# A change to a kernel

A Trainium2 kernel in raw Bass. Each change is traced through the code before it is run; then its result is given, and at the end why.

## The inputs

From the reference program:

~~~python
kernel_name = 'mk_gnn_resnorm_d2_gnn_r8_3ee653'
~~~

The reference program's inputs, by name, type and shape:

~~~text
x: float32 [6250, 64]
src: int32 [200000]
dst: int32 [200000]
edge_type_32: int32 [200000]
edge_weight: float32 [200000]
L0_gnn_weight: float32 [4, 64, 64]
L0_gnn_w_comp: float32 [32, 4]
L0_gnn_bias: float32 [64]
L1_gnn_W: float32 [64, 64]
L1_gnn_b: float32 [64]
~~~

## The kernel

This version passes the check below. Parts that the changes do not touch are left out, as marked.

~~~python
import concourse.bass as bass
from concourse import mybir
from contextlib import ExitStack
N = 6250
E = 200000
D = 64
R = 32
B = 4
P = 128
CH = 8
U = 3
WIN = 44
CHUNKS = -(-E // P)
ITERS = CHUNKS // (CH * U)
TAIL = CHUNKS - ITERS * CH * U
GROUPS = ITERS * U + 1
# ... lines 17 to 21 left out
TILES = -(-N // P)
WB = 107
NPAD = TILES * P + max(WIN, WB)
BATCH = 7
BATCHES = TILES // BATCH
HALF = B // 2
EXTRA = -(-N // WIN)
# ... lines 29 to 32 left out
DENSE_CHUNKS = ITERS * DENSE
# ... lines 34 to 36 left out
BLK = TILES * WB
KEYS = TILES * SPREAD
REACH = SPREAD - 1
OWN = SPREAD - 2
OVER = 4
# ... lines 42 to 46 left out
TURNED_AT = (11, 20, 29, 39, 48, 57)
FIRST_APPLIED = TURNED_AT[0]
# ... lines 49 to 54 left out
CHECKED_AT = TURNED_AT[-1]
OPEN = (8, 18, 27, 36, 46, 55)
QUOTA = {1: (1, 1, 1), 2: (1, 1, 1), 3: (2, 1, 2), 4: (2, 1, 2), 5: (3, 2, 3)}
SLOT = BATCH * P
UNIT = BATCH * WB
BANKS = 4
FETCHES = 4
FETCH_UNTIL = TURNED_AT[1] + 2
# ... lines 63 to 65 left out
def tiles_done(b):
    return BATCH * sum(at <= b for at in TURNED_AT)
def first_hots():
    found, unit = {}, 0
    for step in range(2, FIRST_STEPS):
        found[step] = list(range(unit, unit + (2 if step in TWO_HOTS else 1)))
        unit = found[step][-1] + 1
# ... lines 73 to 79 stand in the diff
        last = max([e for e in QUOTA if TURNED_AT[e] + 2 <= i], default=0)
        if last and i == TURNED_AT[last] + 2:
            for b in apart(range(OPEN[last])):
                entered = last == 1 or b >= OPEN[last - 1]
                first = tiles_done(b) // BATCH if entered else last
                waiting += [(b, k, entered and k == first and first > 0) for k in range(first, last + 1)]
        for s in range(U):
# ... lines 87 to 93 stand in the diff
VISITS, LEFT_OVER, REST = plan_visits()
UNITS = [unit for step in range(ITERS * U) for unit in VISITS[step]] + LEFT_OVER + REST
# ... lines 96 to 105 stand in the diff
EPS = 1e-5
TINY = 1.1754943508222875e-38
assert NORM_AFTER[-1] < len(REST)
assert sum(FETCHED_ROWS) == P and len(FETCHED) <= 32 and FETCHED[-1] < ITERS - 1
assert 0 < TAIL <= CH and TILES == BATCH * BATCHES and GROUPS <= 2 * P
assert len(TURNED_AT) == BATCHES - 1 and sum(n for _, n in KEY_PIECES) == ITERS
assert (B * SPREAD) <= LANE and TAIL <= QUAD and N - 1 + WB <= NPAD and UNIT + WB <= SLOT
LAST = N - (TILES - 1) * P
def gnn_two_layers(nc, x, src, dst, etype, eweight, w0, w_comp, bias0, w1, bias1, out):
# ... lines 115 to 122 left out
    table = nc.dram_tensor("x1_table", (TILES * P, D), f32, kind="Internal").ap()
    block_table = nc.dram_tensor("block_table", (ITERS * P, BLK), f32, kind="Internal").ap()
# ... lines 125 to 129 left out
    with ctx:
# ... lines 131 to 142 left out
        base_int = sb("base_int", [1, GROUPS], i32)
# ... lines 144 to 148 left out
        over_ok = sb("over_ok", [P, OVER])
        over_chunk = sb("over_chunk", [1, OVER], i32)
        over_node = sb("over_node", [1, OVER], i32)
        over_idx = sb("over_idx", [P, OVER], i32)
        over_weights = sb("over_weights", [P, OVER])
# ... lines 154 to 159 left out
        gathered_rows = sb("gathered_rows", [P, U, CH, D + 4])
        y_room = gathered_rows[:, 1, :, :].rearrange("p c f -> p (c f)")[:, 0:BATCH * D].rearrange("p (t f) -> p t f", f=D)
# ... lines 162 to 187 left out
        tail_factors = key_room[0][:, :, :].rearrange("p i j -> p (i j)")[:, 0:TAIL * WIN].rearrange("p (c w) -> p c w", w=WIN)
# ... lines 189 to 199 left out
        win_iota_sb = setup_words(WIN)
# ... lines 201 to 214 left out
        carry_hot = sb("carry_hot", [P, PAIRS, TILES, 2], bf16)
        factors_at = setup_at[0]
        hits_at = factors_at + 2 * CH * B * WIN
        assert hits_at + CH * WIN <= LO_WORDS + NODE_WORDS and KEY_WORDS * 3 >= CHUNKS + GROUPS
        factors = first_room[:, factors_at:hits_at].rearrange("p (q c b w) -> p q c b w", q=2, c=CH, b=B)
        hits = first_room[:, hits_at:hits_at + CH * WIN].rearrange("p (c w) -> p c w", w=WIN)
# ... lines 221 to 237 left out
        x_nodes = sb("x_nodes", [P, TILES, D + 1])
        room = sb("room", [P, 2 * BLK])
        edge_rows = room[:, 0:3 * BLOCKS * P].rearrange("p (a t e) -> p a t e", a=3, t=BLOCKS)
        blocks_out = room[:, :].rearrange("p (b h w) -> p b h w", b=2, h=TILES)
        h_nodes = room[:, 0:TILES * D].rearrange("p (t f) -> p t f", f=D)
        partials = sb("partials", [P, 2, WB])
        acc_room = sb("acc_room", [P, HALF * NPAD])
        acc0 = acc_room[:, 0:HALF * NPAD].rearrange("p (b n) -> p b n", b=HALF)
        acc1 = acc_room[:, 0:NPAD]
        plane = acc_room[:, NPAD:2 * NPAD]
# ... lines 248 to 253 stand in the diff
        for u, (b, k, with_partial) in enumerate(UNITS):
            if u < BEGUN[-1]:
                step = next(n for n in range(ITERS * U) if BEGUN[n + 1] > u)
                n_open = max(e for e in QUOTA if TURNED_AT[e] + 2 <= step // U) + 1
                v = u % n_open
            else:
                v = (u - BEGUN[-1]) % len(slots)
# ... lines 261 to 267 left out
        for u in range(BEGUN[-1]):
            freed = (TURNED_AT[slot_of[u]] + 1) * U + 1 if used_last[u] is None else step_of_unit[used_last[u]]
            loads_begun = max(loads_begun, freed + 1, step_of_unit[u] - 2, UNITS[u][0] * U + 3 * U)
# ... lines 271 to 279 left out
        inv_deg = sb("inv_deg", [P, TILES])
        has_deg = sb("has_deg", [P, TILES])
        types_ps = pb("types_ps", [P, 512])
        coefs_ps = pb("coefs_ps", [P, 512])
        turn_ps = [types_ps, coefs_ps]
        partial_ps = coefs_ps[:, 64:64 + WB]
        dve_ps = pb("dve_ps", [P, 512])
        type_of_row = dve_ps[:, 0:1]
        win_iota = dve_ps[:, R:R + WIN]
        key_words = dve_ps[:, R + WIN:R + WIN + KEYS]
# ... lines 290 to 295 left out
        sums_ps = [pb(f"sums_ps{s}", [P, 512]) for s in range(U)]
        node_ps = pb("node_ps", [P, 512])
        visit_ps = [coefs_ps[:, at:at + WB] for at in (176, 284, 392)]
        dense_ps = [pb("dense_ps", [P, 512]), node_ps, types_ps, sums_ps[2]]
# ... lines 300 to 305 stand in the diff
        dst_loaded = sem("dst_loaded")
        consts_ready = sem("consts_ready")
        pool_step = sem("pool_step")
        params_zeroed = sem("params_zeroed")
# ... lines 310 to 389 left out
        dense_summed = sem("dense_summed")
        chunk_copied = sem("chunk_copied")
        tail_zeroed = sem("tail_zeroed")
        blocks_stored = [sem(f"blocks_stored{r}") for r in range(2)]
        block_applied = sem("block_applied")
        partial_taken = sem("partial_taken")
        partials_stored = [sem(f"partials_stored{r}") for r in range(2)]
        tail_gathered = sem("tail_gathered")
        tail_weighed = sem("tail_weighed")
        unit_loaded = [sem(f"unit_loaded{v}") for v in range(len(slots))]
        unit_read = sem("unit_read")
        unit_added = sem("unit_added")
        tail_summed = sem("tail_summed")
        tail_added = sem("tail_added")
# ... lines 404 to 411 left out
        over_added = sem("over_added")
# ... lines 413 to 416 left out
        PER_PASS = [ITERS * WHOLE + (16 * TAIL if s == 0 else 0) for s in range(U)]
        FREE = 2 * U + 1
        FREE_BANKS = 3
        FREE_HOTS = DENSE
# ... lines 421 to 423 left out
        ALL_HOTS = DENSE_CHUNKS + FREE_HOTS
# ... lines 425 to 429 left out
        START_BANKS = [dense_ps[0][:, :], node_ps[:, :], parts_ps[:, :], window_ps[:, 400:512]]
        def slot_is_free(step):
            return step + FREE - (U - 1)
        def load_passes(engine):
            engine.wait_ge(passes_ready, 1)
            return engine.value_load(n_passes[0:1, 0:1], min_val=1, max_val=EXTRA + 1)
        def load_early(engine):
            engine.wait_ge(early_ready, 1)
            return engine.value_load(early_flag[0:1, 0:1], min_val=0, max_val=1)
        def turned_before(h):
            return sum(at < h for at in TURNED_AT)
# ... lines 441 to 444 left out
        def load_rows(queue, a):
# ... lines 446 to 449 left out
            for t0, t1 in zip(cuts, cuts[1:]):
                loaded = first_rows_loaded if (a, t0) == (SRC, 0) else rows_loaded[a]
                queue.dma_start(to[:, t0:t1, :], rows[t0 * P:t1 * P, :].rearrange("(t p) e -> p t e", p=P)).then_inc(loaded, 16)
            queue.wait_ge(room_zeroed, 1)
            for p0, p1 in even(LEFT):
                queue.dma_start(to[p0:p1, BLOCKS - 1, :], rows[whole + p0:whole + p1, :]).then_inc(rows_loaded[a], 16)
        def load_unit(queue, u):
            b, k, with_partial = UNITS[u]
            v = slot_of[u]
            if used_last[u] is not None:
# ... lines 460 to 467 stand in the diff
            if with_partial:
                queue.wait_ge(partials_stored[b % 2], 16 * (b // 2 + 1))
                queue.dma_start(unit_partial[v], partial_table[b * P:(b + 1) * P, :]).then_inc(unit_loaded[v], 16)
        @block.sync
        def _(sp):
# ... lines 473 to 493 left out
            sp.dma_start(x_nodes[:, 0:TILES - 1, 0:D], x[0:(TILES - 1) * P, :].rearrange("(t p) f -> p t f", p=P)).then_inc(x_loaded, 16)
            for p0, p1 in even(LAST):
                sp.dma_start(x_nodes[p0:p1, TILES - 1, 0:D], x[(TILES - 1) * P + p0:(TILES - 1) * P + p1, :]).then_inc(x_loaded, 16)
            for r in range(2):
                sp.sem_inc(blocks_stored[r], 16)
# ... lines 499 to 504 left out
            def fetch_rows(i):
# ... lines 506 to 512 left out
                for r in range(first, first + FETCHED_ROWS[v], REGISTERS):
                    end = min(r + REGISTERS, first + FETCHED_ROWS[v])
                    _, found = nc.values_load_multi_w_load_instructions(
                        listed_rows[n:n + 1, r:end], engines=[mybir.EngineType.SP], min_val=0, max_val=(N - 1) * D * 4,
                        skip_runtime_bounds_check_because="sources are rows of x, as the reference takes them")
                    for p, at in zip(range(r, end), found):
                        sp.dma_start(fetched_rows[p:p + 1, :].bitcast(u8), x_bytes[:, bass.ds(at, D * 4)]).then_inc(rows_fetched[n % 2], 16)
# ... lines 520 to 522 left out
            def load_types(k, i, r):
                sp.wait_ge(types_hot, (k * (ITERS + 1) + i) * U + 1)
                for c in range(4):
                    rows = whole_types[bass.ds(i, 1), :, c, :].rearrange("i q e -> (i q) e").unsqueeze(0).to_broadcast([R, QUARTERS, P])
                    sp.dma_start(type_rows[R * c:R * c + R, r, :, :], rows).then_inc(types_loaded[r], 16)
            def load_last_types(k, r):
                sp.wait_ge(types_hot, (k * (ITERS + 1) + ITERS) * U + 1)
                for c in range(TAIL):
                    sp.dma_start(type_rows[R * c:R * c + R, r, 0, :], last_types[c:c + 1, :].to_broadcast([R, P])).then_inc(types_loaded[r], 16)
                sp.sem_inc(types_loaded[r], TYPE_LOADS - 16 * TAIL)
            def store_block(b, h):
                done = tiles_done(h)
                sp.wait_ge(chunk_copied, b * DENSE + DENSE + FREE_BANKS)
                sp.dma_start(block_table[bass.ds(b * P, P), done * WB:BLK],
                             blocks_out[:, h % 2, done:TILES, :].rearrange("p h w -> p (h w)")).then_inc(blocks_stored[h % 2], 16)
            def store_partial(b, h):
                sp.wait_ge(partial_taken, b + 1)
                sp.dma_start(partial_table[bass.ds(b * P, P), :], partials[:, h % 2, :]).then_inc(partials_stored[h % 2], 16)
            with sp.If(early == 1):
# ... lines 542 to 549 left out
                for i in range(FIRST_REGULAR, ITERS):
                    if i < ITERS - 2:
                        load_types(0, i + 2, i % 2)
                    elif i == ITERS - 2:
                        load_last_types(0, i % 2)
                    fetch_rows(i)
# ... lines 556 to 562 stand in the diff
                for u in range(at, len(UNITS)):
                    load_unit(sp, u)
            with sp.If(early == 0):
                with sp.Fori(0, passes) as k:
                    for i in range(2):
# ... lines 568 to 575 left out
            sp.dma_start(out[(BATCHES - 1) * BATCH * P:(TILES - 1) * P, :].rearrange("(t p) f -> p t f", p=P),
                         h_nodes[:, (BATCHES - 1) * BATCH:TILES - 1, :]).then_inc(y_stored, 16)
            for p0, p1 in even(LAST):
                sp.dma_start(out[(TILES - 1) * P + p0:(TILES - 1) * P + p1, :], h_nodes[p0:p1, TILES - 1, :]).then_inc(y_stored, 16)
            sp.wait_ge(y_stored, 16 * (BATCHES + 2))
        @block.gpsimd
        def _(pool):
# ... lines 583 to 589 left out
            nc.gpsimd.iota(window_row[:, :, :], pattern=[[0, B], [1, WIN]], base=1, channel_multiplier=0,
                           allow_small_or_imprecise_dtypes=True).then_inc(row_counted, 1)
            nc.gpsimd.iota(places[:, 0, 0, :, :], pattern=[[SPREAD, B], [0, WIN]], base=0, channel_multiplier=0,
# ... lines 593 to 595 left out
            nc.gpsimd.iota(win_iota_sb[:, :], pattern=[[1, WIN]], base=0, channel_multiplier=0,
                           allow_small_or_imprecise_dtypes=True).then_inc(consts_ready, 1)
            nc.gpsimd.iota(win_steps, pattern=[[WIN, EXTRA]], base=WIN, channel_multiplier=0,
# ... lines 599 to 601 left out
            nc.gpsimd.memset(gathered_rows[:, :, :, D:D + 1], 1.0).then_inc(consts_ready, 1)
            nc.gpsimd.iota(key_iota_f, pattern=[[1, KEYS], [0, 2]], base=0, channel_multiplier=0,
                           allow_small_or_imprecise_dtypes=True).then_inc(consts_ready, 1)
            def gather_group(step, s, chunks, rows):
                pool.wait_ge(idx_ready, step + 1)
                pool.sem_inc(gathers_begun, 1)
                for j in range(chunks):
                    pool.indirect_dma_start(gathered_rows[:, s, j, 0:D], None, rows,
                                            bass.IndirectOffsetOnAxis(ap=idx[:, s, j:j + 1], axis=0)
# ... lines 611 to 660 left out
            with pool.If(early == 1):
                pool.wait_ge(blocks_stored[0], 16 * ((ITERS + 1) // 2) + 16)
                pool.wait_ge(block_applied, ITERS)
# ... lines 664 to 668 left out
                for m in range(OVER):
                    pool.indirect_dma_start(gathered_rows[:, 2, m, 0:D], None, table[:, :],
                                            bass.IndirectOffsetOnAxis(ap=over_idx[:, m:m + 1], axis=0)).then_inc(over_gathered, 16)
                for c in range(TAIL):
                    pool.indirect_dma_start(gathered_rows[:, 0, c, 0:D], None, table[:, :],
                                            bass.IndirectOffsetOnAxis(ap=idx[:, 0, c:c + 1], axis=0)).then_inc(tail_gathered, 16)
# ... lines 675 to 682 left out
        def _(act):
# ... lines 684 to 690 left out
            def index_group(done, step, g, s, chunks, count):
                act.wait_ge(done, slot_is_free(step))
                nc.scalar.copy(idx[:, s, 0:chunks], sources[:, bass.ds(g * CH, chunks)]).then_inc(idx_ready, count)
# ... lines 694 to 747 left out
            def clear_upper(b):
                act.wait_ge(nodes_out, b + 1)
                cols = slice(b * BATCH * P, (b + 1) * BATCH * P)
                nc.scalar.copy(acc1[D:P, cols], zero[D:P, 0:1].to_broadcast([P - D, BATCH * P])).then_inc(upper_cleared, 1)
            def copy_self(b, part, bank):
# ... lines 753 to 755 left out
                nc.scalar.copy(acc1[0:D, (b * BATCH + t0) * P:(b * BATCH + t1) * P],
                               bank[0:D, 0:(t1 - t0) * P]).then_inc(self_added, 1)
# ... lines 758 to 766 left out
            def begin_block(b, u, h):
                act.wait_ge(offsets_ready, 1)
                act.wait_ge(blocks_stored[h % 2], u * 16 + 16)
                if tiles_done(h - 2):
                    act.wait_ge(block_applied, b - 1)
                nc.scalar.copy(blocks_out[:, h % 2, :, LEAST:WB], zero[:, 0:1].unsqueeze(2).to_broadcast([P, TILES, WB - LEAST])).then_inc(tail_zeroed, 1)
# ... lines 773 to 777 left out
            def copy_chunk(b, h, j, offset):
# ... lines 779 to 781 left out
                act.wait_ge(dense_summed, n + 1 + FREE_HOTS)
                act.wait_ge(chunk_copied, n + FREE_BANKS)
                nodes = max(NODES_OF[j], REACH)
                nc.scalar.copy(blocks_out[:, h % 2, :, bass.ds(offset, nodes)],
                               dense_ps[j % 4][:, 0:nodes * TILES].rearrange("p (w h) -> p h w", h=TILES)).then_inc(chunk_copied, 1)
# ... lines 787 to 877 left out
        def _(pe):
            pe.sem_inc(group_summed, FREE)
            pe.sem_inc(rows_read, FREE)
            pe.sem_inc(dense_summed, FREE_HOTS)
            pe.sem_inc(block_applied, FIRST_APPLIED)
# ... lines 883 to 954 left out
            def sum_chunk(b, h, j):
# ... lines 956 to 959 left out
                values = NODES_OF[j] * TILES
                main = dense_ps[j % 4][:, 0:values]
                seam = dense_ps[(j + 1) % 4][:, 0:TILES]
                for w in range(3):
                    last = nc.tensor.matmul(main, lo_hot[:, w, j // 2, :, j % 2], node_hot[:, j // 2, 0:values, j % 2],
                                            start=(j == 0 and w == 0), stop=(w == 2), skip_group_check=True)
                    if w == 0 and (j == LAST_BANK or b == 0 and j < LAST_BANK):
                        nc.tensor.matmul(dense_ps[j % 4][:, values:values + TILES], no_node[:, :], no_node[:, 0:TILES],
                                         start=False, stop=True, skip_group_check=True)
                last.then_inc(dense_summed, 1)
# ... lines 970 to 974 left out
            def sum_parts(step, s, q, use, chunks, count, fetched=None):
# ... lines 976 to 980 left out
                for c in range(chunks):
                    lane, k = c % QUAD * LANE, c // QUAD
                    rows = fetched_rows[:, :] if fetched is not None and c == chunks - 1 else gathered_rows[:, s, c, 0:D]
# ... lines 984 to 986 left out
            def place_parts(step, q, chunks, count):
# ... lines 988 to 991 left out
                for k in range(quads):
                    for h in range(2):
                        last = nc.tensor.matmul(window_ps[D * h:D * h + D, 0:HALF * WIN], parts[:, q, k, :],
# ... lines 995 to 997 left out
            def sum_over():
                pe.wait_ge(over_gathered, 16 * OVER)
                pe.wait_ge(over_weighed, 1)
                for m in range(OVER):
# ... lines 1002 to 1007 stand in the diff
                pe.wait_ge(window_added, slot_is_free(step))
                for j in range(chunks):
                    if layer == 0:
                        for h in range(2):
                            last = nc.tensor.matmul(sums_ps[s][D * h:D * h + D, 0:HALF * WIN], gathered_rows[:, s, j, 0:D],
                                                    factors[:, q, j, HALF * h:HALF * h + HALF, :].rearrange("p b w -> p (b w)"),
                                                    start=(j == 0), stop=(j == chunks - 1))
                    else:
                        last = nc.tensor.matmul(sums_ps[s][0:D + 1, 0:WIN], gathered_rows[:, s, j, 0:D + 1],
# ... lines 1017 to 1021 left out
            def apply_block(b, h):
# ... lines 1023 to 1026 left out
                for t in range(done):
                    side = t % 2 * D
                    last = nc.tensor.matmul(partial_ps[side:side + D, :], x_nodes[:, t, 1:D + 1], blocks_out[:, h % 2, t, :],
                                            start=(t < 2), stop=(t >= done - 2))
                last.then_inc(block_applied, 1)
            def transform(layer, b, bank):
                for t in range(BATCH):
                    cols = slice((b * BATCH + t) * P, (b * BATCH + t + 1) * P)
                    if layer == 0:
                        to = bank[:, t * D:(t + 1) * D]
                        for c in range(HALF):
                            last = nc.tensor.matmul(to, acc0[:, c, cols], w0_sb[:, c, :], start=(c == 0), stop=(c == HALF - 1))
                    else:
                        last = nc.tensor.matmul(bank[:, t * (D + 1):(t + 1) * (D + 1)], acc1[0:D + 1, cols], w1_deg[:, :], start=True, stop=True)
                last.then_inc(nodes_out, 1)
            def turn_x1(b, part, bank, first):
                t0, t1 = ((0, 4), (4, BATCH))[part]
                pe.wait_ge(x1_normed, b + 1)
                for t in range(t0, t1):
                    last = nc.tensor.transpose(bank[0:D, (t - t0) * P:(t - t0 + 1) * P], x_nodes[:, b * BATCH + t, first:first + D], ident[:, :])
                last.then_inc(x1_turned, 1)
            def sum_unit_of_block(u, to):
                b, k, with_partial = UNITS[u]
# ... lines 1050 to 1058 left out
            def visit_late(u):
                if u >= BEGUN[-1] + BANKS:
                    pe.wait_ge(unit_added, u - BANKS + 1)
                sum_unit_of_block(u, dense_ps[u % BANKS][:, 0:WB])
            def use_coefs(step):
                pe.wait_ge(coefs_weighted, step + 1)
                if BEGUN[step]:
                    pe.wait_ge(unit_added, BEGUN[step])
            def transform_near(b):
# ... lines 1068 to 1078 stand in the diff
                    cols = slice((b * BATCH + t) * P, (b * BATCH + t + 1) * P)
                    last = nc.tensor.matmul(bank[:, t * (D + 1):(t + 1) * (D + 1)], acc1[:, cols], w1_twice[:, :], start=True, stop=True)
                last.then_inc(nodes_out, 1)
            with pe.If(early == 1):
                def look_up(i, s):
                    look_up_coefs(i * U + s, s, CH, 1)
                def sum_rows(i, s, q):
                    last = s == U - 1
                    use = i * WHOLE + WHOLE - 16 * sum(last and at <= i for at in FETCHED)
                    sum_parts(i * U + s, s, q, use, CH, 1, FETCHED.index(i) if last and i in FETCHED else None)
                def place(i, s, q):
                    place_parts(i * U + s, q, CH, 1)
# ... lines 1091 to 1096 left out
                for step in range(2, FIRST_STEPS):
                    i, s = divmod(step, U)
                    b, t = divmod(step - 2, U)
                    sum_rows(b, t, step % 2)
# ... lines 1101 to 1103 left out
                    place(b, t, step % 2)
                    look_up(i, s)
                for i in range(FIRST_REGULAR, ITERS):
                    turns = TURNED_AT.index(i) if i in TURNED_AT else None
                    turned = TURNED_AT.index(i - 1) if i - 1 in TURNED_AT else None
                    taken = turned_before(i - 1)
                    for s in range(U):
# ... lines 1111 to 1120 left out
                        sum_rows(*of_last, step % 2)
                        for j in range(j0 + 2, j0 + 5):
                            sum_chunk(i, i, j)
                        place(*of_last, step % 2)
# ... lines 1125 to 1131 left out
                        for u in range(BEGUN[step], BEGUN[step + 1]):
                            sum_unit_of_block(u, visit_ps[u - BEGUN[step]])
                        look_up(i, s)
                        if turns is not None and s == 0:
                            pe.wait_ge(window_added, (i - 1) * U + 1 + FREE)
                            transform(0, turns, parts_ps)
                        if turned is not None and s > 0:
                            turn_x1(turned, s - 1, parts_ps, 1)
# ... lines 1140 to 1155 stand in the diff
                pe.wait_ge(partial_taken, ITERS)
                pe.wait_ge(coefs_weighted, ITERS * U + 1 + U)
                for u in range(TURN_AT, len(UNITS)):
# ... lines 1159 to 1174 stand in the diff
                    pe.wait_ge(counts_reset, k + 1)
                    pe.sem_inc(passes_begun, 1)
                    with pe.Fori(0, ITERS) as i:
                        for s in range(U):
                            look_up_coefs(k * STEPS + i * U + s, s, CH, 1)
                            sum_group(0, k * STEPS + i * U + s, s, s % 2, i * WHOLE + WHOLE, CH, 1)
                    look_up_coefs(k * STEPS + ITERS * U, 0, TAIL, U)
                    sum_group(0, k * STEPS + ITERS * U, 0, 0, ITERS * WHOLE + 16 * TAIL, TAIL, U)
# ... lines 1183 to 1192 left out
                with pe.Fori(0, passes) as k:
# ... lines 1194 to 1199 left out
                    sum_group(1, kk * STEPS + ITERS * U, 0, 0, ITERS * WHOLE + 16 * TAIL, TAIL, U)
# ... lines 1201 to 1206 left out
        def _(dve):
            nc.vector.memset(edge_rows[:, :, BLOCKS - 1, :], 0.0).then_inc(room_zeroed, 1)
            nc.vector.memset(x_nodes[:, TILES - 1, 0:D], 0.0)
# ... lines 1210 to 1304 left out
            nc.vector.tensor_scalar(worst[:, :], worst[:, :], most, float(OVER + 1), ALU.is_gt, ALU.mult).then_inc(test_step, 1)
# ... lines 1306 to 1383 left out
            nc.vector.tensor_scalar(over_ok[:, :], over_top[:, 0:OVER], 0.0, None, ALU.is_gt).then_inc(over_step, 1)
            nc.vector.tensor_scalar(over_chunk[:, :], over_top[0:1, 0:OVER], -1.0, 0.0, ALU.add, ALU.max).then_inc(over_step, 1)
# ... lines 1386 to 1390 left out
            def take_locals():
                nc.vector.tensor_tensor(tail_local[:, :], dests[:, DENSE_CHUNKS:CHUNKS], first_base[:, GROUPS - 1:GROUPS].to_broadcast([P, TAIL]),
                                        ALU.subtract).then_inc(windows_known, 1)
                nc.vector.tensor_copy(base_int[:, :], first_base[0:1, :]).then_inc(windows_known, 1)
                for n, (bank, (i0, i1)) in enumerate(zip(START_BANKS, START_ITERS)):
                    cols = slice(i0 * DENSE, i1 * DENSE)
                    dve.wait_ge(starts_spread, n + 1 if n < len(START_ITERS) - 1 else n + 2)
                    nc.vector.tensor_tensor(dests[:, cols], dests[:, cols], bank[:, 0:(i1 - i0) * DENSE], ALU.subtract).then_inc(chunks_local, 1)
# ... lines 1399 to 1437 left out
            def make_hots(b, s):
# ... lines 1439 to 1454 left out
                dve.wait_ge(dense_summed, n + min(j1 + 1, DENSE))
# ... lines 1456 to 1473 left out
            def weigh_parts(step, g, q, chunks, count):
# ... lines 1475 to 1477 left out
                nc.vector.tensor_copy(key_now.unsqueeze(2), window_keys[:, :, bass.ds(g, 1)]).then_inc(key_taken, count)
# ... lines 1479 to 1525 left out
            def add_window(layer, step, g, s, count):
                node = dve.value_load(base_int[0:1, bass.ds(g, 1)], min_val=0, max_val=N)
                dve.wait_ge(group_summed, step + 1 + FREE)
                dve.wait_ge(window_added, step + FREE)
                if layer == 0:
                    last = nc.vector.tensor_tensor(acc0[:, :, bass.ds(node, WIN)], acc0[:, :, bass.ds(node, WIN)],
                                                   sums_ps[s][:, 0:HALF * WIN].rearrange("p (b w) -> p b w", b=HALF),
                                                   ALU.add)
                else:
                    last = nc.vector.tensor_tensor(acc1[0:D + 1, bass.ds(node, WIN)], acc1[0:D + 1, bass.ds(node, WIN)],
                                                   sums_ps[s][0:D + 1, 0:WIN], ALU.add)
                last.then_inc(window_added, count)
            def first_windows(done):
                whole = (GROUPS - 1) * CH
                nc.vector.tensor_copy(base[:, :], first_base[0:1, :]).then_inc(done, 1)
                nc.vector.tensor_copy(base_int[:, :], first_base[0:1, :]).then_inc(done, 1)
# ... lines 1542 to 1548 left out
            def move_windows(done, k):
                dve.wait_ge(done, k * 3 + 4)
                nc.vector.tensor_scalar(base[:, :], base[:, :], float(WIN), float(N), ALU.add, ALU.min).then_inc(done, 1)
                nc.vector.tensor_scalar(local_dst[:, :], local_dst[:, :], float(WIN), None, ALU.subtract).then_inc(done, 1)
                dve.wait_ge(done, k * 3 + 6)
                nc.vector.tensor_copy(base_int[:, :], base[:, :]).then_inc(done, 1)
# ... lines 1555 to 1629 left out
            with dve.If(early == 1):
# ... lines 1631 to 1634 left out
                def back(i, s):
                    add_window(0, i * U + s, i * U + s, 0, 1)
                def take_partial(b, h):
                    dve.wait_ge(block_applied, b + 1)
                    dve.wait_ge(partials_stored[h % 2], (b if h % 2 == 0 else b - 1) * 8)
                    nc.vector.tensor_copy(partials[:, h % 2, :], partial_ps).then_inc(partial_taken, 1)
                take_locals()
                for step in range(FIRST_STEPS):
# ... lines 1643 to 1646 left out
                    if step >= U:
                        back(*divmod(step - U, U))
# ... lines 1649 to 1659 left out
                def node_of(b):
                    if b not in near_nodes:
                        near_nodes.clear()
                        four = range(b - b % 4, min(b - b % 4 + 4, ITERS))
                        _, nodes = nc.values_load_multi_w_load_instructions(
                            base_int[0:1, four[0] * U:four[-1] * U + 1:U], engines=[mybir.EngineType.DVE], min_val=0, max_val=N,
                            skip_runtime_bounds_check_because="a window begins at the least of some destinations, which lie in 0 to N - 1")
                        near_nodes.update(zip(four, nodes))
                    return near_nodes[b]
                def add_unit(u, of, node):
                    dve.wait_ge(unit_read, u + 1)
                    settled = u - 1 if u and abs(UNITS[u][0] - UNITS[u - 1][0]) > 1 else u
                    if settled > 0:
                        dve.wait_ge(unit_added, settled)
                    nc.vector.tensor_tensor(acc1[:, bass.ds(node, WB)], acc1[:, bass.ds(node, WB)], of, ALU.add).then_inc(unit_added, 1)
                def list_over():
                    dve.wait_ge(over_step, 6)
                    _, chunks = nc.values_load_multi_w_load_instructions(
                        over_chunk[0:1, 0:OVER], engines=[mybir.EngineType.DVE], min_val=0, max_val=DENSE_CHUNKS - 1,
                        skip_runtime_bounds_check_because="a chunk's number is one of 1 to DENSE_CHUNKS, or 0 where none is listed")
                    all_starts = starts[:, :, :].rearrange("p i j -> p (i j)")
                    for m, c in enumerate(chunks):
                        at = bass.ds(c, 1)
# ... lines 1683 to 1689 left out
                def add_over(u):
                    _, nodes = nc.values_load_multi_w_load_instructions(
                        over_node[0:1, 0:OVER], engines=[mybir.EngineType.DVE], min_val=0, max_val=N + SPREAD,
                        skip_runtime_bounds_check_because="a node of a listed chunk is one of N, and the first chunk's first stands where none is listed")
# ... lines 1694 to 1705 stand in the diff
                    for u in range(BEGUN[step], BEGUN[step + 1]):
                        add_unit(u, visit_ps[u - BEGUN[step]], node_of(UNITS[u][0]))
                def add_late(u):
                    add_unit(u, dense_ps[u % BANKS][:, 0:WB], node_of(UNITS[u][0]))
                for i in range(FIRST_REGULAR, ITERS):
                    turns = TURNED_AT.index(i) if i in TURNED_AT else None
                    turned = TURNED_AT.index(i - 1) if i - 1 in TURNED_AT else None
                    taken = turned_before(i - 1)
                    for s in range(U):
# ... lines 1715 to 1718 left out
                        back(*divmod(step - U, U))
# ... lines 1720 to 1728 left out
                        elif i < ITERS - 1:
# ... lines 1730 to 1738 left out
                compare_types(0, ITERS // 2, 1, 0, TAIL, U)
                back(ITERS - 1, 0)
                front(ITERS - 1, U - 1, 0)
                take_of(ITERS * U - 1)
                weigh_parts(ITERS * U, ITERS * U, 1, TAIL, U)
                take_partial(ITERS - 1, ITERS - 1)
                for c in range(TAIL):
                    last = nc.vector.tensor_scalar(tail_factors[:, c, :], win_iota, tail_local[:, c:c + 1],
                                                   weights[:, DENSE_CHUNKS + c:DENSE_CHUNKS + c + 1], ALU.is_equal, ALU.mult)
# ... lines 1748 to 1783 stand in the diff
                end_norm(1, b)
            with dve.If(early == 0):
                first_windows(base_ready)
                dve.wait_ge(base_ready, 4)
                with dve.Fori(0, passes) as k:
                    step0 = k * STEPS
                    with dve.Fori(0, ITERS // 2) as m:
                        for r in range(2):
                            for s in range(U):
# ... lines 1793 to 1795 left out
                                add_window(0, step0 + at, at, s, 1)
                    for s in range(U):
# ... lines 1798 to 1800 left out
                        add_window(0, step0 + at, at, s, 1)
                    compare_types(k, ITERS // 2, 1, 0, TAIL, U)
                    weigh(0, step0 + ITERS * U, ITERS * U, 0, TAIL, U)
                    add_window(0, step0 + ITERS * U, ITERS * U, 0, U)
# ... lines 1805 to 1812 left out
                nc.vector.memset(acc1[D:D + 1, :], 1.0).then_inc(ones_row_set, 1)
# ... lines 1814 to 1816 left out
                with dve.Fori(0, passes) as k:
                    step0 = (k + passes) * STEPS
                    with dve.Fori(0, ITERS) as i:
                        for s in range(U):
                            weigh(1, step0 + i * U + s, i * U + s, s % 2, CH, 1)
                            add_window(1, step0 + i * U + s, i * U + s, s, 1)
                    weigh(1, step0 + ITERS * U, ITERS * U, 0, TAIL, U)
                    add_window(1, step0 + ITERS * U, ITERS * U, 0, U)
# ... lines 1825 to 1831 left out
_FILL = {'src': 0, 'dst': N - 1, 'edge_type_32': 0, 'edge_weight': 0}
# ... lines 1833 to 1849 left out
~~~

## The check

Each version is built for the chip and then run in the instruction-level simulator with its race detector on. The run must end, and the outputs must be finite and agree with the reference within bounds. A version can fail by a data race, a semaphore race, a deadlock, NaN or inf, wrong values, a read of memory that it has not written, or a refusal by the build. The simulator fills memory that was never written with NaN and refuses most reads of bytes that still belong to an earlier tile. The race detector takes semaphore waits and drains, with what follows from them, as order. Queue order serves between TensorE's matmuls and transposes, except in the row-tile case below; on another engine it does not order a compute instruction's write after an earlier compute instruction's read, whatever the distance. It also counts as data races, when nothing orders them, two engines on one PSUM bank and 32-partition quadrant, reads included; two matmuls from different row tiles of one tiling mode into one bank and quadrant; and two Pool instructions in which different Q7 cores both read or both write the same 16 partitions, the cores being counted from each operand's start partition. A wait on an engine's compute instruction covers its earlier compute instructions. Most reads of SBUF or PSUM bytes last written under another tensor's name are refused, padding included.

## Change 1, to the kernel above

~~~diff
--- before.py
+++ after.py
@@ -73,7 +73,7 @@
     assert unit == FIRST_STEPS + 1
     return found
 def apart(blocks):
-    return [b for m in range(0, len(blocks), 4) for b in (m + 1, m + 3, m, m + 2) if b < len(blocks)]
+    return [blocks[n] for m in range(0, len(blocks), 4) for n in (m + 1, m + 3, m, m + 2) if n < len(blocks)]
 def plan_visits():
     steps, waiting = {}, []
     for i in range(ITERS):
@@ -87,7 +87,7 @@
             n = QUOTA[last][s] if last else 0
             steps[i * U + s], waiting = waiting[:n], waiting[n:]
     rest = []
-    for b in apart(range(ITERS)):
+    for b in apart(range(TURNED_AT[-1])) + apart(range(TURNED_AT[-1], ITERS)):
         first = tiles_done(b) // BATCH if b >= OPEN[-1] else BATCHES - 1
         rest += [(b, k, b >= OPEN[-1] and k == first) for k in range(first, BATCHES)]
     return steps, waiting, rest
@@ -96,10 +96,11 @@
 BEGUN = [sum(len(VISITS[m]) for m in range(n)) for n in range(ITERS * U + 1)]
 REST_AT = len(UNITS) - len(REST)
 LATE_AT = BEGUN[-1]
-LATE_FIRST = 2
-TURN_AT = LATE_AT + 10
+LATE_FIRST = 6
+LATE_SECOND = 7
+TURN_AT = REST_AT
 COMPLETES = [max(n for n, (b, _, _) in enumerate(REST) if b < at) for at in TURNED_AT]
-OVER_AT = 16
+OVER_AT = 20
 TRANSFORM_AFTER = [max(n + 2, OVER_AT + 3 * b + 3) for b, n in enumerate(COMPLETES)]
 TAKE_AFTER = [n + 2 for n in TRANSFORM_AFTER]
 NORM_AFTER = [n + 4 for n in TRANSFORM_AFTER]
@@ -248,6 +249,10 @@
         slots = [plane[:, k * SLOT:(k + 1) * SLOT] for k in range(BATCHES - 1)]
         slots += [first_room[:, at:at + SLOT] for at in range(0, LO_WORDS + NODE_WORDS + 6 * KEY_WORDS - SLOT + 1, SLOT)]
         n_early_slots = BATCHES - 1
+        n_dense_slots = len(slots)
+        room_at = [at for at in range(TILES * D, 2 * BLK - SLOT + 1, SLOT)]
+        room_at = [at for at in room_at if at >= BLK] + [at for at in room_at if at < BLK]
+        slots += [room[:, at:at + SLOT] for at in room_at]
         unit_tiles = [at[:, 0:UNIT].rearrange("p (t w) -> p t w", w=WB) for at in slots]
         unit_partial = [at[:, UNIT:UNIT + WB] for at in slots]
         slot_of, used_last, loads_of, loads_until, free_at = [], [], [0] * len(slots), [], {}
@@ -300,6 +305,7 @@
         window_ps, parts_ps = sums_ps[0], sums_ps[1]
         over_ps = sums_ps[2]
         over_sums = coefs_ps[0:D, 0:OVER]
+        tail_sums = partial_ps[0:D, 0:WIN]
         y_ps = [window_ps, parts_ps]
         x_loaded = sem("x_loaded")
         params_loaded = sem("params_loaded")
@@ -460,8 +466,13 @@
                 queue.wait_ge(unit_read, used_last[u] + 1)
             elif v < n_early_slots:
                 queue.wait_ge(x1_normed, v + 1)
+            elif v < n_dense_slots:
+                queue.wait_ge(dense_summed, ALL_HOTS)
             else:
-                queue.wait_ge(dense_summed, ALL_HOTS)
+                held = range(ITERS - 2, ITERS) if room_at[v - n_dense_slots] < BLK else range(ITERS - 2, ITERS - 1)
+                queue.wait_ge(block_applied, held[-1] + 1)
+                for of in held:
+                    queue.wait_ge(blocks_stored[of % 2], 16 * (of // 2 + 1) + 16)
             queue.wait_ge(blocks_stored[b % 2], 16 * (b // 2 + 1) + 16)
             queue.dma_start(unit_tiles[v].rearrange("p t w -> p (t w)"),
                          block_table[b * P:(b + 1) * P, k * UNIT:(k + 1) * UNIT]).then_inc(unit_loaded[v], 16)
@@ -556,7 +567,7 @@
                     if tiles_done(i - 1):
                         store_partial(i - 1, i - 1)
                     store_block(i, i)
-                at = BEGUN[-1] + n_early_slots
+                at = BEGUN[-1] + n_dense_slots
                 for u in range(BEGUN[-1], at):
                     load_unit(sp, u)
                 store_partial(ITERS - 1, ITERS - 1)
@@ -1002,6 +1013,13 @@
                     last = nc.tensor.matmul(over_sums[:, m:m + 1], gathered_rows[:, 2, m, 1:D + 1], over_weights[:, m:m + 1],
                                             start=True, stop=True)
                 last.then_inc(over_summed, 1)
+            def sum_tail():
+                pe.wait_ge(tail_gathered, 16 * TAIL)
+                pe.wait_ge(tail_weighed, 1)
+                for c in range(TAIL):
+                    last = nc.tensor.matmul(tail_sums, gathered_rows[:, 0, c, 1:D + 1], tail_factors[:, c, :],
+                                            start=(c == 0), stop=(c == TAIL - 1))
+                last.then_inc(tail_summed, 1)
             def sum_group(layer, step, s, q, use, chunks, count):
                 pe.wait_ge(rows_gathered[s], use)
                 pe.wait_ge(factors_ready, step + 2)
@@ -1068,11 +1086,11 @@
                 bank = y_ps[b % 2]
                 if b == 0:
                     pe.wait_ge(self_added, 2 * BATCHES)
-                    pe.wait_ge(over_added, OVER)
+                    pe.wait_ge(tail_added, 1)
                 if b < BATCHES - 1:
                     pe.wait_ge(unit_added, REST_AT + 1 + COMPLETES[b])
                 else:
-                    pe.wait_ge(tail_added, 1)
+                    pe.wait_ge(unit_added, len(UNITS))
                 if b >= 2:
                     pe.wait_ge(nodes_read, BATCHES + b - 1)
                 for t in range(BATCH):
@@ -1140,16 +1158,19 @@
                 use_coefs(ITERS * U)
                 apply_block(ITERS - 1, ITERS - 1)
                 look_up_coefs(ITERS * U, 0, TAIL, U)
-                for s in range(1, U):
-                    sum_rows(ITERS - 1, s, s % 2)
-                    place(ITERS - 1, s, s % 2)
+                sum_rows(ITERS - 1, 1, 1)
+                place(ITERS - 1, 1, 1)
+                for u in range(LATE_AT, LATE_AT + LATE_FIRST):
+                    visit_late(u)
+                sum_rows(ITERS - 1, 2, 0)
+                place(ITERS - 1, 2, 0)
+                for u in range(LATE_AT + LATE_FIRST, LATE_AT + LATE_SECOND):
+                    visit_late(u)
                 sum_parts(ITERS * U, 0, 1, ITERS * WHOLE + 16 * TAIL, TAIL, U)
                 place_parts(ITERS * U, 1, TAIL, U)
-                for u in range(LATE_AT, LATE_AT + LATE_FIRST):
-                    visit_late(u)
                 pe.wait_ge(window_added, ALL_SUMMED)
                 transform(0, BATCHES - 1, window_ps)
-                for u in range(LATE_AT + LATE_FIRST, TURN_AT):
+                for u in range(LATE_AT + LATE_SECOND, TURN_AT):
                     visit_late(u)
                 turn_x1(BATCHES - 1, 0, parts_ps, 1)
                 turn_x1(BATCHES - 1, 1, window_ps, 1)
@@ -1159,16 +1180,9 @@
                     visit_late(u)
                     if u - REST_AT == OVER_AT:
                         sum_over()
+                        sum_tail()
                     if u - REST_AT in TRANSFORM_AFTER:
                         transform_near(TRANSFORM_AFTER.index(u - REST_AT))
-                bank = dense_ps[len(UNITS) % BANKS]
-                pe.wait_ge(tail_gathered, 16 * TAIL)
-                pe.wait_ge(tail_weighed, 1)
-                pe.wait_ge(unit_added, len(UNITS) - BANKS + 1)
-                for c in range(TAIL):
-                    last = nc.tensor.matmul(bank[0:D, 0:WIN], gathered_rows[:, 0, c, 1:D + 1], tail_factors[:, c, :],
-                                            start=(c == 0), stop=(c == TAIL - 1))
-                last.then_inc(tail_summed, 1)
                 transform_near(BATCHES - 1)
             with pe.If(early == 0):
                 with pe.Fori(0, passes) as k:
@@ -1694,12 +1708,18 @@
                     dve.wait_ge(self_added, 2 * BATCHES)
                     dve.wait_ge(upper_cleared, BATCHES)
                     dve.wait_ge(over_summed, 1)
+                    dve.wait_ge(tail_summed, 1)
                     dve.wait_ge(unit_added, u)
                     for m, node in enumerate(nodes):
                         if m:
                             dve.wait_ge(over_added, m)
                         nc.vector.tensor_tensor(acc1[0:D, bass.ds(node, 1)], acc1[0:D, bass.ds(node, 1)], over_sums[:, m:m + 1],
                                                 ALU.add).then_inc(over_added, 1)
+                def add_tail():
+                    node = dve.value_load(base_int[0:1, ITERS * U:ITERS * U + 1], min_val=0, max_val=N)
+                    dve.wait_ge(over_added, OVER)
+                    nc.vector.tensor_tensor(acc1[0:D, bass.ds(node, WIN)], acc1[0:D, bass.ds(node, WIN)], tail_sums,
+                                            ALU.add).then_inc(tail_added, 1)
                 def take_of(step):
                     if step % U == 1 and tiles_done(step // U - 1):
                         take_partial(step // U - 1, step // U - 1)
@@ -1748,36 +1768,34 @@
                 last.then_inc(tail_weighed, 1)
                 add_bias(BATCHES - 1)
                 back(ITERS - 1, 1)
-                back(ITERS - 1, 2)
-                add_window(0, ITERS * U, ITERS * U, 0, U)
                 for u in range(LATE_AT, LATE_AT + LATE_FIRST):
                     add_late(u)
+                back(ITERS - 1, 2)
+                for u in range(LATE_AT + LATE_FIRST, LATE_AT + LATE_SECOND):
+                    add_late(u)
+                add_window(0, ITERS * U, ITERS * U, 0, U)
                 take_x1(BATCHES - 1, window_ps)
                 begin_norm(0, BATCHES - 1)
-                for u in range(LATE_AT + LATE_FIRST, LATE_AT + LATE_FIRST + 2):
+                for u in range(LATE_AT + LATE_SECOND, LATE_AT + LATE_SECOND + 2):
                     add_late(u)
                 end_norm(0, BATCHES - 1)
-                for u in range(LATE_AT + LATE_FIRST + 2, len(UNITS)):
+                for u in range(LATE_AT + LATE_SECOND + 2, len(UNITS)):
                     n = u - REST_AT
                     if n >= 0 and UNITS[u][0] >= OPEN[-1] and max(b for b, _, _ in UNITS[REST_AT:u] + [(0, 0, 0)]) < OPEN[-1]:
                         dve.wait_ge(self_added, 2 * BATCHES)
                         dve.wait_ge(upper_cleared, BATCHES)
                     if n == OVER_AT + 1:
-                        dve.wait_ge(over_added, OVER)
+                        dve.wait_ge(tail_added, 1)
                     add_late(u)
                     if n == OVER_AT:
                         add_over(u + 1)
+                        add_tail()
                     if n in TAKE_AFTER:
                         b = TAKE_AFTER.index(n)
                         take_y(b, y_ps[b % 2])
                         begin_norm(1, b)
                     if n in NORM_AFTER:
                         end_norm(1, NORM_AFTER.index(n))
-                node = dve.value_load(base_int[0:1, ITERS * U:ITERS * U + 1], min_val=0, max_val=N)
-                dve.wait_ge(tail_summed, 1)
-                dve.wait_ge(unit_added, len(UNITS))
-                nc.vector.tensor_tensor(acc1[0:D, bass.ds(node, WIN)], acc1[0:D, bass.ds(node, WIN)],
-                                        dense_ps[len(UNITS) % BANKS][0:D, 0:WIN], ALU.add).then_inc(tail_added, 1)
                 b = BATCHES - 1
                 take_y(b, y_ps[b % 2])
                 begin_norm(1, b)
~~~

### Trace

1. The diff in order.
 - `apart` now indexes `blocks[n]`.
 - `rest` is ordered as blocks below `TURNED_AT[-1]`, then the others.
 - `LATE_FIRST` becomes 6, `LATE_SECOND` is 7, `TURN_AT` is `REST_AT`, `OVER_AT` is 20.
 - `slots` gains pieces of `room`, so `unit_loaded` grows.
 - `tail_sums` is a view of `partial_ps` (bank of `coefs_ps`).
 - `load_unit` gets waits for room slots.
 - SP loads `n_dense_slots` units before `store_partial(ITERS - 1)`.
 - `sum_tail` and `add_tail` move the tail from the end to `OVER_AT`. `transform_near` exchanges its waits.
 - PE and DVE put late visits between the last window groups.

2. Constants. CHUNKS = 1563, ITERS = 65, TAIL = 3, TILES = 49, BATCHES = 7, WB = 107, BLK = 5243, SLOT = 896, NPAD = 6379.

3. `apart`. For `range(57)` the last group m = 56 yields only 56. For `range(57, 65)` the order is 58, 60, 57, 59, 62, 64, 61, 63. All 65 blocks appear once. Calls starting at 0 are unchanged.

4. Visit counts. New waiting units are 29, 29, 38, 49 and 57 at iterations 22, 31, 41, 50 and 59. Service is 27, 30, up to 45, 45 and 48, leaving 2, 1, 0, 4 and 13. So `BEGUN[-1]` = 189 and LEFT_OVER has 13 units, of blocks 45, 47, 47, 44, 46, 46, 49, 51, 48, 50, 53, 52, 54. REST_AT = TURN_AT = 202, beyond `LATE_SECOND + 2` = 9 units.
 REST has 67 units, blocks 55 and 56 having two each. COMPLETES = 11, 19, 30, 39, 47, 58; TRANSFORM_AFTER = 23, 26, 32, 41, 49, 60; NORM_AFTER ends at 64, so `NORM_AFTER[-1] < len(REST)` holds.

5. Room slots. `room_at` is 3136, 4032, …, 9408, eight pieces, reordered with 5824 upward first; the last ends at 10304 of 10486. `h_nodes` ends at 3136, so they are disjoint. Does a slot overwrite a live block? Half 1 last holds block 63, half 0 block 64. For offsets from BLK on, `held` is 63; below it, 63 and 64, which also suits 4928, straddling both halves.
 `block_applied` starts at FIRST_APPLIED = 11, so 64 and 65 mark these blocks applied. `blocks_stored[1]` ends at 16·32+16 = 528 and `[0]` at 544, exactly the waits. Those stores wait `chunk_copied`, covering ACT's earlier writes too. The room hazard is closed by these two waits. `room` is one tensor, so the bytes keep its name.

6. SP order: can a load placed before `store_partial(64)` need that partial? A load waits on a partial only `if with_partial`, which in REST needs block 55 or later, first at REST position 53, unit 255. LEFT_OVER blocks end at 54 and their partials were stored in the loop. `n_dense_slots` depends on `LO_WORDS`, which is left out, but it would have to exceed 66 to reach unit 255. `dense_summed` reaches ALL_HOTS from `sum_chunk`, before PE's late work. No cycle.

7. First late visits: which banks? 189 to 192 use `u % 4` = 1, 2, 3, 0: `node_ps`, `types_ps`, `sums_ps[2]`, `dense_ps[0]`, with no wait of their own. Their last readers are ACT's `copy_chunk` for block 64. `apply_block(64, 64)` comes earlier on PE and reads all 107 columns of the first 42 tiles in half 0 of `blocks_out`; its waits are left out, but that read needs all of ACT's copies. `sum_rows` and `place` use `parts_ps` and `window_ps`, which are other banks.

8. Deadlock between PE and DVE? PE visits 193 and 194 wait `unit_added` 190 and 191. DVE's `add_late(189)` follows `back(ITERS - 1, 1)`, whose `group_summed` comes from `place(ITERS - 1, 1, 1)`, already issued. Before it DVE runs `front` for step 194 and `weigh_parts` for step 195 with q = 1; that q was last used by step 193, also issued before the visits. Some waits there, and those before the `tail_factors` writes, are left out.
 Then PE does step 194 and visit 195 (`unit_added` ≥ 192), while DVE does `back(ITERS - 1, 2)`, `add_late(195)`, `add_window(195)`. PE's `sum_parts` for 195 precedes the transform; visits 196 to 201 wait for at most 198, i.e. units through 197, which DVE adds before `end_norm`. `turn_x1` then gets its normed batch. The orders match.

9. Do early `add_late` calls overwrite `acc0` data, since `acc1` is its first half? Block 54 ends near node 5300, below 5376, where the last batch starts; the last windows lie near 6200. Batch 5 must already hold its self term. Blocks 47 onward touch it, and `turn_x1(5)` used `parts_ps` at iteration 58, a bank that later `sum_parts` calls refill, so ACT's copies must precede them; the exact wait is left out. `plane` slots end at 5376, leaving the last batch's second half alone.

10. `add_unit` ordering. `settled` is `u - 1` when blocks differ by more than one. The new suffix 56, 58, 60, 57, 59, 62, 64, 61, 63 steps by at least 2, so roughly 192 nodes against WB = 107. Two units back are covered by the wait.

11. Tail. `sum_tail` writes `coefs_ps` partitions 0–63, columns 64–107; `over_sums` is columns 0–3. Its start clears written-bits over the whole bank; the Trainium skill's PSUM page says bits are cleared, not data, so finished over sums survive. PE waits `partial_taken` ITERS and `coefs_weighted` before this loop, which frees the bank.
 Does DVE read `over_sums` while PE writes the tail in that bank? `add_over` now has `dve.wait_ge(tail_summed, 1)` before the reads: closed.
 Rows: Pool issues the tail gathers directly after the over gathers with no wait between, so the data can arrive for n = 20. These depend on the last batch's norm, done long before.

12. `add_tail` waits `over_added` OVER; `add_late` at n = 21 waits `tail_added`. `transform_near(0)`, after n = 23, waits `tail_added` too, and later batches follow in PE order. The last batch waits `unit_added` len(UNITS). The removed block's waits on `tail_gathered` and `tail_weighed` reappear in `sum_tail`. DVE writes during a transform lie beyond its batch: block 11 begins near node 1057 while batch 0 ends at 896; block 57 near 5480 against 5376.

13. Weighing. No fault appears. The riskiest new access is the DMA into `room`, closed by `block_applied` and the two `blocks_stored` waits; next is the visit order around `back`, where some DVE waits are left out. The forecast is that it passes, with residual risk of a hang there.

Verdict before the run: it passes the check (chance of passing: 80 in 100).

### Result

The version passed the check. It also gave the right result on a Trainium2 chip.

## Why change 1 passed

A near version failed with a data race:

~~~text
PsumBankConflict: PSUM bank conflict (core 0): DVE READ(coefs_ps) and the earlier PE WRITE(coefs_ps) both use PSUM bank 1, partitions 0-31, and nothing orders them: the earlier instruction is PE instruction #15869 and engine DVE is only synchronized with PE instructions through #15866.
Prior Instruction I-43773 :  PE Matmult out=[dt.float32@coefs_ps_set+64:[[512, 64], [1, 44]]] in=[dt.float32@key_room0_set+88:[[240, 128], [1, 44]], dt.float32@gathered_rows_set+137:[[1632, 128], [1, 64]]] start_tensor_calc=False stop_tensor_calc=True tile_size=(128, 64) tile_position=(0, 0)  update:S[tail_summed]++1
[cut]
~~~

From that version to this one:

~~~diff
--- before.py
+++ after.py
@@ -1709,4 +1709,5 @@
                     dve.wait_ge(upper_cleared, BATCHES)
                     dve.wait_ge(over_summed, 1)
+                    dve.wait_ge(tail_summed, 1)
                     dve.wait_ge(unit_added, u)
                     for m, node in enumerate(nodes):
@@ -1717,5 +1718,4 @@
                 def add_tail():
                     node = dve.value_load(base_int[0:1, ITERS * U:ITERS * U + 1], min_val=0, max_val=N)
-                    dve.wait_ge(tail_summed, 1)
                     dve.wait_ge(over_added, OVER)
                     nc.vector.tensor_tensor(acc1[0:D, bass.ds(node, WIN)], acc1[0:D, bass.ds(node, WIN)], tail_sums,
~~~

The place that could most easily break is the bank of `coefs_ps`. `over_sums = coefs_ps[0:D, 0:OVER]` and `tail_sums = partial_ps[0:D, 0:WIN]` lie in it at different columns, on the same partitions 0–63. PE calls `sum_over()` and then `sum_tail()` with no wait between on DVE's reads of `over_sums` (`tail_weighed` marks only DVE's earlier factor writes), so the tail matmuls can still be writing while DVE's `add_over` reads `over_sums`. `dve.wait_ge(over_summed, 1)` covers only PE's earlier matmuls.

In this version `dve.wait_ge(tail_summed, 1)` stands in `add_over` before the first read. `last.then_inc(tail_summed, 1)` sits on the last tail matmul, so both groups are finished.

The near version had that wait only in `add_tail`, after the reads. Its message names a DVE READ of `coefs_ps` against PE instruction #15869, the tail matmul that updates `tail_summed`, with DVE synchronized only through #15866. That gap of three fits TAIL = 3 matmuls after the over sums; the DVE instruction itself is not named, but is likely the first `add_over` read.

The deciding rule, from the stated check, the message and the Trainium skill's PSUM page alike: two engines must be ordered by bank and quadrant, not by address. The skill page measures such collisions as error 1004 with wrong data; no chip run of the near version is shown.

The trace in hindsight. The forecast was right. Step 11 decided it: it asked whether DVE reads `over_sums` while PE writes the tail in that bank, and closed it with the moved wait. Step 9's "`plane` slots end at 5376" counts within `plane`, which is `acc0`'s second half, so it holds: the last batch starts at node 5376. Step 9 is one block late in "Blocks 47 onward touch it": at about 96 nodes a block, block 46 starts near node 4416 and its 107 columns pass 4480, where batch 5 starts, so block 46 touches it too; the need for the self term is the same. Steps 6, 7, 8 and 9 rested partly on left-out lines. The pass settles, for the simulator, the open doubts about a hang around `back` and about batch 5's self term; the chip run also gave the right result.

To carry over. When a change moves a matmul group into a PSUM bank and quadrant that hold another group's finished sums, and PE does not wait for the reads of those sums before it, check that the reading engine waits for the last matmul into that bank and quadrant before its first read, not merely for the group it reads.
